# A change to a kernel

A Trainium2 kernel in Tile for eight cores. Each change is traced through the code before it is run; then its result is given, and at the end why.

## The inputs

From the reference program:

~~~python
kernel_name = 'mk_seq_postln_d2_jaxref_r8_36e66a'
~~~

The reference program's inputs, by name, type and shape, before any split over the cores:

~~~text
L0_attn_x: bfloat16 [4, 512, 512]
L0_attn_Wqkv: bfloat16 [512, 384]
L0_attn_bqkv: bfloat16 [384]
L0_attn_Wo: bfloat16 [128, 512]
L0_attn_bo: bfloat16 [512]
L0_ffn_gate_w: bfloat16 [2048, 512]
L0_ffn_gate_scale: bfloat16 [2048, 1]
L0_ffn_up_w: bfloat16 [2048, 512]
L0_ffn_up_scale: bfloat16 [2048, 1]
L0_ffn_down_w: bfloat16 [512, 2048]
L0_ffn_down_scale: bfloat16 [512, 1]
L1_attn_Wqkv: bfloat16 [512, 384]
L1_attn_bqkv: bfloat16 [384]
L1_attn_Wo: bfloat16 [128, 512]
L1_attn_bo: bfloat16 [512]
L1_ffn_w1: bfloat16 [1376, 512]
L1_ffn_w2: bfloat16 [1376, 512]
L1_ffn_w3: bfloat16 [512, 1376]
~~~

## The kernel

This version passes the check below.

~~~python
import math
import concourse.bass as bass
from concourse import mybir
from concourse.masks import make_identity
A = mybir.AluOpType
AF = mybir.ActivationFunctionType
AX = mybir.AxisListType
BF = mybir.dt.bfloat16
F32 = mybir.dt.float32
I16 = mybir.dt.int16
I32 = mybir.dt.int32
EIGHT = ("core_a", "core_b", "hbm")
NF4 = [-1.0, -0.6961928009986877, -0.5250730514526367, -0.39491748809814453, -0.28444138169288635,
       -0.18477343022823334, -0.09105003625154495, 0.0, 0.07958029955625534, 0.16093020141124725,
       0.24611230194568634, 0.33791524171829224, 0.44070982933044434, 0.5626170039176941,
       0.7229568362236023, 1.0]
BOUNDS = [(a + b) * 0.5 for a, b in zip(NF4[:-1], NF4[1:])]
NSCALE = 32766.0
def _bf(v):
    import numpy as np
    u = np.array([v], np.float32).view(np.uint32).astype(np.uint64)
    u = ((u + 0x7FFF + ((u >> 16) & 1)) >> 16) << 16
    return float(u.astype(np.uint32).view(np.float32)[0])
def _chain(codes):
    steps, acc = [], 0.0
    for c in codes:
        d = _bf(_bf(c) - acc)
        steps.append(d)
        acc = _bf(acc + d)
    return steps
def input_shard_spec():
    return {
        "L0_attn_x": (("core_a", "core_b"), None, None),
        "L0_ffn_gate_w": (EIGHT, None),
        "L0_ffn_gate_scale": (EIGHT, None),
        "L0_ffn_up_w": (EIGHT, None),
        "L0_ffn_up_scale": (EIGHT, None),
        "L0_ffn_down_w": (None, EIGHT),
        "L1_ffn_w1": (None, EIGHT),
        "L1_ffn_w2": (None, EIGHT),
        "L1_ffn_w3": (EIGHT, None),
    }
def kernel(tc, ins, outs):
    nc = tc.nc
    E = mybir.EngineType
    pid = nc.partition_id()
    with tc.sbuf_pool(name="cst", bufs=1) as cp, tc.sbuf_pool(name="wk", bufs=2) as wk, tc.sbuf_pool(name="hp", bufs=1) as hp, \
            tc.psum_pool(name="ps", bufs=2) as ps, \
            tc.manual_schedule(engines={E.PE, E.Activation, E.DVE, E.Pool, E.SP}):
        _body(tc, nc, pid, ins, outs, cp, wk, hp, ps)
def _body(tc, nc, pid, ins, outs, cp, wk, hp, ps):
    V, S, P, T = nc.vector, nc.scalar, nc.gpsimd, nc.tensor
    half2 = (pid % 2) * 2
    pair0 = (pid // 2) * 2
    out = outs[0][:, :, :].rearrange("b s d -> (b s) d")
    G = [list(range(8))]
    SC = 1.0 / math.sqrt(128.0)
    def ct(shape, dt, name):
        return cp.tile(shape, dt, name=name)
    def bank(tag, dt=F32):
        return ps.tile([128, 512] if dt == F32 else [128, 1024], dt, name=tag, tag=tag)
    xa = ct([128, 4, 512], BF, "xa")
    x_d = ins["L0_attn_x"][0, :, :].rearrange("(h p j) c -> p h (j c)", h=2, p=128, j=2)
    gw = ct([128, 2, 512], BF, "gw")
    uw = ct([128, 2, 512], BF, "uw")
    dw = ct([128, 4, 256], BF, "dw")
    wqkv = [ct([128, 4, 384], BF, f"wqkv{l}") for l in range(2)]
    wo = [ct([128, 512], BF, f"wo{l}") for l in range(2)]
    bqkv = [ct([128, 3], BF, f"bqkv{l}") for l in range(2)]
    bob = [ct([128, 512], BF, f"bob{l}") for l in range(2)]
    gsc = ct([128, 3, 4], BF, "gsc")
    nf = ct([128, 33, 64], BF, "nf")
    part = ct([128, 3], F32, "part")
    pall = ct([128, 8, 3], F32, "pall")
    guT = [ct([128, 2, 4, 128], BF, f"guT{j}") for j in range(2)]
    guA = [ct([128, 8, 2, 4, 128], BF, f"guA{j}") for j in range(2)]
    dT = ct([128, 2, 512], BF, "dT")
    dA = ct([128, 8, 2, 512], BF, "dA")
    w12T = ct([128, 1376], BF, "w12T")
    w12A = ct([128, 8, 1376], BF, "w12A")
    w3A = ct([128, 8, 11, 64], BF, "w3A")
    kv = ct([128, 512], BF, "kv")
    kvA = ct([128, 8, 512], BF, "kvA")
    yo = [ct([128, 512], BF, f"yo{i}") for i in range(2)]
    g0 = guA[0][:].rearrange("p r m c h -> p (r m c h)")
    yA = [g0[:, 4096 * i:4096 * (i + 1)].rearrange("p (r d) -> p r d", r=8) for i in range(2)]
    shared = [pall, guA[0], guA[1], dA, w12A, w3A, kvA]
    with tc.collective(replica_groups=G, shared_outs=[t[:] for t in shared], sems=9) as cc:
        P.memset(nf[:, 10:11, :], 0.0)
        P.memset(nf[:, 21:22, :], 0.0)
        P.memset(nf[:, 32:33, :], 0.0)
        P.memset(gsc[:, 0:2, 2:4], 0.0)
        w3T = ct([128, 11, 64], BF, "w3T")
        P.memset(w3T[96:128, 10, :], 0.0)
        mhalf = ct([128, 1], F32, "mhalf")
        P.memset(mhalf[:], -0.5)
        ident = ct([128, 128], BF, "ident")
        make_identity(nc, ident[:])
        ones = ct([128, 128], F32, "ones")
        P.memset(ones[:], 1.0)
        bqf = [ct([128, 3], F32, f"bqf{l}") for l in range(2)]
        sp = ct([128, 3, 4], F32, "sp")
        sn = ct([128, 3, 4], F32, "sn")
        def load_wqkv(l):
            nc.sync.dma_start(out=wqkv[l][:], in_=ins[f"L{l}_attn_Wqkv"][:, :].rearrange("(k p) f -> p k f", p=128))
        def load_wo(l):
            nc.sync.dma_start(out=wo[l][:], in_=ins[f"L{l}_attn_Wo"][:, :])
            nc.sync.dma_start(out=bob[l][:], in_=ins[f"L{l}_attn_bo"][:].unsqueeze(0).to_broadcast([128, 512]))
        def load_b(l, eng):
            with nc.allow_non_contiguous_dma(reason="small bias"):
                eng.dma_start(out=bqkv[l][:], in_=ins[f"L{l}_attn_bqkv"][:].rearrange("(k p) -> p k", p=128))
        nc.sync.dma_start(out=gw[:], in_=ins["L0_ffn_gate_w"][:, :].rearrange("(j p) d -> p j d", p=128))
        nc.sync.dma_start(out=uw[:], in_=ins["L0_ffn_up_w"][:, :].rearrange("(j p) d -> p j d", p=128))
        nc.sync.dma_start(out=dw[:], in_=ins["L0_ffn_down_w"][:, :].rearrange("(b p) h -> p b h", p=128))
        nc.sync.dma_start(out=xa[:].rearrange("p (h j) c -> p h (j c)", h=2), in_=x_d)
        load_wqkv(0)
        with nc.allow_non_contiguous_dma(reason="small scales"):
            S.dma_start(out=gsc[:, 0, 0:2], in_=ins["L0_ffn_gate_scale"][:, :].rearrange("(j p) o -> p (j o)", p=128))
            S.dma_start(out=gsc[:, 1, 0:2], in_=ins["L0_ffn_up_scale"][:, :].rearrange("(j p) o -> p (j o)", p=128))
            S.dma_start(out=gsc[:, 2, 0:4], in_=ins["L0_ffn_down_scale"][:, :].rearrange("(j p) o -> p (j o)", p=128))
        load_b(0, S)
        load_wo(0)
        for w, key in ((0, "L1_ffn_w1"), (1, "L1_ffn_w2")):
            src = ins[key][:, :]
            nc.sync.dma_start(out=nf[:, 11 * w:11 * w + 10, :], in_=src[0:1280, :].rearrange("(p t) d -> p t d", t=10))
            nc.sync.dma_start(out=nf[0:96, 11 * w + 10, :], in_=src[1280:1376, :])
        w3f = ins["L1_ffn_w3"][:, :].rearrange("(pr two) h -> pr (two h)", two=2)
        for g in range(4):
            n = min(704, 2752 - 704 * g)
            nc.sync.dma_start(out=nf[32 * g:32 * g + 32, 22:33, :].rearrange("p a b -> p (a b)")[:, 0:n],
                              in_=w3f[:, 704 * g:704 * g + n])
        load_b(1, nc.sync)
        load_wqkv(1)
        load_wo(1)
        def evac_bias(dst, src, bias, eng):
            if eng == "s":
                S.activation(out=dst, in_=src, func=AF.Identity, bias=bias)
            else:
                V.tensor_scalar(out=dst, in0=src, scalar1=bias, scalar2=None, op0=A.add)
        def copy(dst, src, eng):
            if eng == "s":
                S.activation(out=dst, in_=src, func=AF.Copy)
            else:
                V.tensor_copy(dst, src)
        sems = list(cc.sems)
        def bcast(dst, src, rep, sizes=None):
            s = sems.pop(0)
            inc = cc.remote_dma_broadcast_einops(dst, src, remote_sem=s, repeat=rep, sizes=sizes)
            cc.wait_inc(s, inc, acquire=[dst])
        def nf4(b0, finish):
            nb, N = 11, 704
            src = nf[:, b0:b0 + nb, :]
            am = wk.tile([128, 11], F32, name="am")
            V.tensor_reduce(out=am[:], in_=src, axis=AX.X, op=A.max, apply_absolute_value=True)
            rc = wk.tile([128, 11], F32, name="rc")
            V.tensor_scalar(out=rc[:], in0=am[:], scalar1=1e-30, scalar2=1.0 / NSCALE, op0=A.max, op1=A.mult)
            rv = wk.tile([128, 11], F32, name="rv")
            V.reciprocal(rv[:], rc[:])
            yield 950
            ni = wk.tile([128, 704], I16, name="ni")
            V.tensor_tensor(out=ni[:].rearrange("p (a b) -> p a b", b=64), in0=src,
                            in1=rv[:].unsqueeze(2).to_broadcast([128, nb, 64]), op=A.mult)
            yield 800
            neg = list(zip(range(6, -1, -1), _chain(NF4[6::-1])))
            pos = list(zip(range(7, 15), _chain(NF4[8:])))
            nacc = pacc = None
            for k in range(8):
                if k < 7:
                    i, d = neg[k]
                    t = wk.tile([128, 704], BF, name="nt", bufs=5)
                    V.tensor_scalar(out=t[:], in0=ni[:], scalar1=BOUNDS[i] * NSCALE, scalar2=d, op0=A.is_le, op1=A.mult)
                    if nacc is None:
                        nacc = t
                    else:
                        a2 = wk.tile([128, 704], BF, name="na")
                        P.tensor_tensor(out=a2[:], in0=nacc[:], in1=t[:], op=A.add)
                        nacc = a2
                    yield 255
                i, d = pos[k]
                t = wk.tile([128, 704], BF, name="pa") if pacc is None else wk.tile([128, 704], BF, name="pt", bufs=1)
                V.tensor_scalar(out=t[:], in0=ni[:], scalar1=BOUNDS[i] * NSCALE, scalar2=d, op0=A.is_gt, op1=A.mult)
                if pacc is None:
                    pacc = t
                else:
                    a2 = wk.tile([128, 704], BF, name="pa")
                    V.tensor_tensor(out=a2[:], in0=pacc[:], in1=t[:], op=A.add)
                    pacc = a2
                yield 690
            yield 0
            finish(pacc, nacc, am)
            yield 1300
        def join(dst, pacc, nacc, am):
            sm = wk.tile([128, 704], BF, name="nsum", bufs=1)
            V.tensor_tensor(out=sm[:], in0=pacc[:], in1=nacc[:], op=A.add)
            V.tensor_tensor(out=dst, in0=sm[:].rearrange("p (a b) -> p a b", b=64),
                            in1=am[:].unsqueeze(2).to_broadcast([128, 11, 64]), op=A.mult)
        w12q = ct([128, 11, 2, 64], BF, "w12q")
        w3q = ct([128, 11, 64], BF, "w3q")
        w3o = ct([64, 1376], BF, "w3o")
        def finish12():
            for t0 in (0, 8):
                n = min(8, 11 - t0)
                pt = bank("tp", BF)
                cols = 0
                for t in range(t0, t0 + n):
                    r = 128 if t < 10 else 96
                    T.transpose(pt[:, cols:cols + r], w12q[0:r, t, :, :].rearrange("p a b -> p (a b)"), ident[0:r, 0:r])
                    cols += r
                S.activation(out=w12T[:, t0 * 128:t0 * 128 + cols], in_=pt[:, 0:cols], func=AF.Copy)
            bcast(w12A[:], w12T[:], "R (i q) f -> S (R q) i f", {"i": 8, "q": 16})
        def scatter3():
            w3qf = w3q[:].rearrange("p a b -> p (a b)")
            for g, f0, n, odd, h0 in ((0, 0, 704, 0, 0), (1, 0, 672, 0, 704), (1, 672, 32, 1, 0), (2, 0, 704, 1, 32), (3, 0, 640, 1, 736)):
                nc.sync.dma_start(out=w3o[odd:64:2, h0:h0 + n], in_=w3qf[32 * g:32 * g + 32, f0:f0 + n])
        def finish3():
            pt = bank("tp", BF)
            w3p = w3o[:, 0:1280].rearrange("o (p t) -> o t p", t=10)
            for t in range(11):
                if t < 10:
                    T.transpose(pt[:, t * 64:(t + 1) * 64], w3p[:, t, :], ident[0:64, 0:64])
                else:
                    T.transpose(pt[0:96, t * 64:(t + 1) * 64], w3o[:, 1280:1376], ident[0:64, 0:64])
            S.activation(out=w3T[:, 0:10, :].rearrange("p a b -> p (a b)"), in_=pt[:, 0:640], func=AF.Copy)
            S.activation(out=w3T[0:96, 10, :], in_=pt[0:96, 640:704], func=AF.Copy)
            bcast(w3A[:].rearrange("p r t o -> p r (t o)"), w3T[:].rearrange("p t o -> p (t o)"), "R p f -> S p R f")
        def nf4_all():
            yield from nf4(0, lambda p, n, a: join(w12q[:, :, 0, :], p, n, a))
            yield from nf4(11, lambda p, n, a: join(w12q[:, :, 1, :], p, n, a))
            finish12()
            yield 10
            yield from nf4(22, lambda p, n, a: join(w3q[:], p, n, a))
            scatter3()
            yield 4000
            finish3()
            yield 10
        gen = nf4_all()
        def fill(budget):
            while budget > 0:
                c = next(gen, None)
                if c is None:
                    return
                budget -= c
        scr = hp.tile([128, 1024], BF, name="da")
        S.activation(out=scr[:], in_=gw[:].rearrange("p a b -> p (a b)"), func=AF.Abs, accum_out=part[:, 0:1])
        V.tensor_reduce(out=part[:, 1:2], in_=uw[:].rearrange("p a b -> p (a b)"), axis=AX.X, op=A.add,
                        apply_absolute_value=True)
        scr2 = hp.tile([128, 1024], BF, name="db")
        S.activation(out=scr2[:], in_=dw[:].rearrange("p a b -> p (a b)"), func=AF.Abs, accum_out=part[:, 2:3])
        bcast(pall[:].rearrange("p r k -> p r k"), part[:], "R p k -> S p R k")
        V.tensor_copy(sp[:], gsc[:])
        V.tensor_scalar(out=sn[:], in0=gsc[:], scalar1=-1.0, scalar2=None, op0=A.mult)
        V.tensor_copy(bqf[0][:], bqkv[0][:])
        xT = ct([128, 4, 512], BF, "xT")
        for cpair in range(2):
            pt = bank("tp", BF)
            for ci in range(2):
                c = cpair * 2 + ci
                for k in range(4):
                    T.transpose(pt[:, ci * 512 + k * 128: ci * 512 + (k + 1) * 128], xa[:, k, c * 128:(c + 1) * 128], ident[:])
            copy(xT[:, cpair * 2:cpair * 2 + 2, :].rearrange("p a b -> p (a b)"), pt[:], "vs"[cpair])
        red = ct([128, 3], F32, "red")
        V.tensor_reduce(out=red[:], in_=pall[:].rearrange("p r k -> p k r"), axis=AX.X, op=A.add)
        tp = bank("o")
        T.matmul(tp[:, 0:3], lhsT=ones[:], rhs=red[:], start=True, stop=True)
        thr = ct([128, 2, 3], F32, "thr")
        k7 = 0.7 / (2048.0 * 512.0)
        V.tensor_scalar(out=thr[:, 0, :], in0=tp[:, 0:3], scalar1=k7, scalar2=None, op0=A.mult)
        V.tensor_scalar(out=thr[:, 1, :], in0=tp[:, 0:3], scalar1=-k7, scalar2=None, op0=A.mult)
        def ternary(dst_p, dst_n, src, m, col):
            V.tensor_scalar(out=dst_p, in0=src, scalar1=thr[:, 0, m:m + 1], scalar2=sp[:, m, col:col + 1], op0=A.is_gt, op1=A.mult)
            V.tensor_scalar(out=dst_n, in0=src, scalar1=thr[:, 1, m:m + 1], scalar2=sn[:, m, col:col + 1], op0=A.is_lt, op1=A.mult)
        def gu_piece(j):
            for m, w in ((0, gw), (1, uw)):
                a = wk.tile([128, 512], BF, name="ta")
                b = wk.tile([128, 512], BF, name="tb")
                ternary(a[:], b[:], w[:, j, :], m, j)
                pt = bank("tp")
                for c in range(4):
                    T.matmul(pt[:, c * 128:(c + 1) * 128], lhsT=a[:, c * 128:(c + 1) * 128], rhs=ident[:], start=True, stop=False)
                    T.matmul(pt[:, c * 128:(c + 1) * 128], lhsT=b[:, c * 128:(c + 1) * 128], rhs=ident[:], start=False, stop=True)
                S.activation(out=guT[j][:, m, :, :].rearrange("p a b -> p (a b)"), in_=pt[:], func=AF.Copy)
            bcast(guA[j][:].rearrange("p r m c h -> p r (m c h)"), guT[j][:].rearrange("p m c h -> p (m c h)"),
                  "R p f -> S p R f")
        def d_piece():
            da = hp.tile([128, 4, 256], BF, name="da")
            db = hp.tile([128, 4, 256], BF, name="db")
            for b4 in range(4):
                ternary(da[:, b4, :], db[:, b4, :], dw[:, b4, :], 2, b4)
            for j in range(2):
                pt = bank("tp")
                for b4 in range(4):
                    T.matmul(pt[:, b4 * 128:(b4 + 1) * 128], lhsT=da[:, b4, j * 128:(j + 1) * 128], rhs=ident[:], start=True, stop=False)
                    T.matmul(pt[:, b4 * 128:(b4 + 1) * 128], lhsT=db[:, b4, j * 128:(j + 1) * 128], rhs=ident[:], start=False, stop=True)
                S.activation(out=dT[:, j, :], in_=pt[:], func=AF.Copy)
            bcast(dA[:].rearrange("p r j o -> p r (j o)"), dT[:].rearrange("p j o -> p (j o)"), "R p f -> S p R f")
        def bias_row(l):
            bp = bank("o")
            T.matmul(bp[:], lhsT=bqkv[l][:, 2:3].to_broadcast([128, 128]), rhs=wo[l][:], start=True, stop=True)
            b = ct([128, 512], F32, f"bo{l}")
            V.tensor_tensor(out=b[:], in0=bp[:], in1=bob[l][:], op=A.add)
            return b
        def scores(l, i, keys):
            sc = bank("o")
            T.matmul(sc[:], lhsT=QT[l][:, i * 128:(i + 1) * 128], rhs=keys, start=True, stop=True)
            nm = wk.tile([128, 1], F32, name=f"nm{i}")
            mx = wk.tile([128, 1], F32, name=f"mx{i}")
            V.tensor_reduce(out=mx[:], in_=sc[:], axis=AX.X, op=A.max)
            V.tensor_scalar(out=nm[:], in0=mx[:], scalar1=-SC, scalar2=None, op0=A.mult)
            pr = hp.tile([128, 512], BF, name=f"pr{i}")
            sm = wk.tile([128, 1], F32, name=f"sm{i}")
            S.activation(out=pr[:], in_=sc[:], func=AF.Exp, bias=nm[:], scale=SC, accum_out=sm[:])
            return pr, sm
        def probsT(pr, i, eng):
            pt = bank("tp", BF)
            for k in range(4):
                T.transpose(pt[:, k * 128:(k + 1) * 128], pr[:, k * 128:(k + 1) * 128], ident[:])
            pT = hp.tile([128, 4, 128], BF, name=f"pT{i}")
            copy(pT[:].rearrange("p a b -> p (a b)"), pt[:, 0:512], eng)
            return pT
        def pv_wo(l, i, pT, vals, eng):
            op = bank("u")
            for k in range(4):
                T.matmul(op[:, 0:128], lhsT=vals(k), rhs=pT[:, k, :], start=k == 0, stop=k == 3)
            oT = wk.tile([128, 128], BF, name=f"oT{i}")
            copy(oT[:], op[:, 0:128], eng)
            wp = bank("g")
            T.matmul(wp[:], lhsT=oT[:], rhs=wo[l][:], start=True, stop=True)
            return wp
        def residual(wp, sm, xb, i):
            ri = wk.tile([128, 1], F32, name=f"ri{i}")
            V.reciprocal(ri[:], sm[:])
            y = hp.tile([128, 512], F32, name=f"y{i}")
            V.scalar_tensor_tensor(out=y[:], in0=wp[:], scalar=ri[:], in1=xb[:, i, :], op0=A.mult, op1=A.add)
            return y
        def layernorm(y, dst, i, view=lambda a: a):
            st = wk.tile([128, 6], F32, name=f"st{i}")
            V.bn_stats(out=st[:], in_=y[:])
            mv = wk.tile([128, 2], F32, name=f"mv{i}")
            V.bn_aggr(out=mv[:], in_=st[:])
            ve = wk.tile([128, 1], F32, name=f"ve{i}")
            V.tensor_scalar(out=ve[:], in0=mv[:, 1:2], scalar1=1e-5, scalar2=None, op0=A.add)
            rs = wk.tile([128, 1], F32, name=f"rs{i}")
            P.tensor_tensor(out=rs[:], in0=ve[:], in1=mhalf[:], op=A.pow)
            V.tensor_scalar(out=dst, in0=view(y[:]), scalar1=mv[:, 0:1], scalar2=rs[:], op0=A.subtract, op1=A.mult)
        def transposed(src, dst, i, eng):
            pt = bank("tp", BF)
            for c in range(4):
                T.transpose(pt[:, c * 128:(c + 1) * 128], src[:, c * 128:(c + 1) * 128], ident[:])
            copy(dst[:, :, i * 128:(i + 1) * 128], pt[:, 0:512].rearrange("p (a b) -> p a b", a=4), eng)
        def gate_up(tiles, gl, ul, xTt, hid, n0=0, nt=256, budget=0):
            gp, up = bank("g"), bank("u")
            rows = tiles[0][1]
            for dstp, wl in ((gp, gl), (up, ul)):
                for n, (t, _) in enumerate(tiles):
                    for c in range(4):
                        T.matmul(dstp[0:rows, n * nt:(n + 1) * nt], lhsT=wl(t, c, rows), rhs=xTt[:, c, n0:n0 + nt],
                                 start=c == 0, stop=c == 3)
            N = len(tiles) * nt
            sg = wk.tile([128, 512], BF, name="sg")
            S.activation(out=sg[0:rows, 0:N], in_=gp[0:rows, 0:N], func=AF.Silu)
            t = tiles[0][0]
            V.tensor_tensor(out=hid[0:rows, t:t + len(tiles), n0:n0 + nt], in0=up[0:rows, 0:N].rearrange("p (a b) -> p a b", b=nt),
                            in1=sg[0:rows, 0:N].rearrange("p (a b) -> p a b", b=nt), op=A.mult)
            fill(budget)
        KT = ct([128, 512], BF, "KT0")
        QT = [ct([128, 256], BF, f"QT{l}") for l in range(2)]
        V0 = ct([128, 4, 128], BF, "V0")
        kp = bank("g")
        for c in range(4):
            T.matmul(kp[:], lhsT=wqkv[0][:, c, 128:256], rhs=xT[:, c, :], start=c == 0, stop=c == 3)
        evac_bias(KT[:], kp[:], bqf[0][:, 1:2], "s")
        qp = bank("u")
        for c in range(4):
            T.matmul(qp[:], lhsT=wqkv[0][:, c, 0:128], rhs=xT[:, c, :], start=c == 0, stop=c == 3)
        gu_piece(0)
        V.tensor_scalar(out=QT[0][:].rearrange("p (a b) -> p a b", a=2), in0=qp[:].rearrange("p (a b) -> p a b", a=4)[:, bass.ds(half2, 2), :],
                        scalar1=bqf[0][:, 0:1], scalar2=None, op0=A.add)
        gu_piece(1)
        vp = bank("g")
        for k in range(4):
            for c in range(4):
                T.matmul(vp[:, k * 128:(k + 1) * 128], lhsT=xT[:, c, k * 128:(k + 1) * 128],
                         rhs=wqkv[0][:, c, 256:384], start=c == 0, stop=c == 3)
        S.activation(out=V0[:].rearrange("p a b -> p (a b)"), in_=vp[:], func=AF.Copy)
        bo0 = bias_row(0)
        pr0, sm0 = scores(0, 0, KT[:])
        pr1, sm1 = scores(0, 1, KT[:])
        xb = hp.tile([128, 2, 512], F32, name="xb", tag="xb")
        P.tensor_tensor(out=xb[:], in0=xa[:, bass.ds(half2, 2), :], in1=bo0[:].unsqueeze(1).to_broadcast([128, 2, 512]), op=A.add)
        pT0 = probsT(pr0, 0, "v")
        pT1 = probsT(pr1, 1, "s")
        wp0 = pv_wo(0, 0, pT0, lambda k: V0[:, k, :], "v")
        wp1 = pv_wo(0, 1, pT1, lambda k: V0[:, k, :], "s")
        x1 = ct([128, 2, 512], BF, "x1")
        x1T = hp.tile([128, 4, 256], BF, name="x1T", tag="xTt")
        y0 = residual(wp0, sm0, xb, 0)
        layernorm(y0, x1[:, 0, :], 0)
        transposed(x1[:, 0, :], x1T, 0, "s")
        hid = hp.tile([128, 16, 256], BF, name="hid", tag="hid")
        def gu0(j, i):
            for t in (8 * j, 8 * j + 4):
                gate_up([(t + k, 128) for k in range(4)], lambda t, c, r: guA[t // 8][:, t % 8, 0, c, :],
                        lambda t, c, r: guA[t // 8][:, t % 8, 1, c, :], x1T, hid, n0=i * 128, nt=128, budget=1450)
        gu0(0, 0)
        y1 = residual(wp1, sm1, xb, 1)
        layernorm(y1, x1[:, 1, :], 1)
        transposed(x1[:, 1, :], x1T, 1, "s")
        d_piece()
        gu0(0, 1)
        gu0(1, 0)
        gu0(1, 1)
        V.tensor_copy(bqf[1][:], bqkv[1][:])
        x2 = ct([128, 2, 512], BF, "x2")
        x2T = hp.tile([128, 4, 256], BF, name="x2T", tag="xTt")
        kvb = {}
        def down0(i):
            dp = bank("o")
            for t in range(16):
                T.matmul(dp[:], lhsT=hid[:, t, i * 128:(i + 1) * 128], rhs=dA[:, t % 8, t // 8, :], start=t == 0, stop=t == 15)
            return dp
        def ln2(dp, i):
            y = hp.tile([128, 512], F32, name=f"y{i}")
            V.tensor_tensor(out=y[:], in0=dp[:], in1=x1[:, i, :], op=A.add)
            layernorm(y, x2[:, i, :], i)
        def kv_proj(i):
            s = slice(i * 128, (i + 1) * 128)
            kp = bank("g")
            for c in range(4):
                T.matmul(kp[:, 0:128], lhsT=wqkv[1][:, c, 128:256], rhs=x2T[:, c, s], start=c == 0, stop=c == 3)
            evac_bias(kv[:, s], kp[:, 0:128], bqf[1][:, 1:2], "s")
            vp = bank("u")
            for c in range(4):
                T.matmul(vp[:, 0:128], lhsT=x2T[:, c, s], rhs=wqkv[1][:, c, 256:384], start=c == 0, stop=c == 3)
            copy(kv[:, 256 + i * 128:384 + i * 128], vp[:, 0:128], "v")
        def q_proj(i):
            s = slice(i * 128, (i + 1) * 128)
            qp = bank("g")
            for c in range(4):
                T.matmul(qp[:, 0:128], lhsT=wqkv[1][:, c, 0:128], rhs=x2T[:, c, s], start=c == 0, stop=c == 3)
            evac_bias(QT[1][:, s], qp[:, 0:128], bqf[1][:, 0:1], "s")
        fill(1500)
        dp0 = down0(0)
        bo1 = bias_row(1)
        dp1 = down0(1)
        fill(1500)
        ln2(dp0, 0)
        fill(1500)
        transposed(x2[:, 0, :], x2T, 0, "s")
        kv_proj(0)
        q_proj(0)
        xb1 = hp.tile([128, 2, 512], F32, name="xb1", tag="xb")
        P.tensor_tensor(out=xb1[:, 0, :], in0=x2[:, 0, :], in1=bo1[:], op=A.add)
        ln2(dp1, 1)
        transposed(x2[:, 1, :], x2T, 1, "s")
        kv_proj(1)
        bcast(kvA[:], kv[:], "R p f -> S p R f")
        q_proj(1)
        P.tensor_tensor(out=xb1[:, 1, :], in0=x2[:, 1, :], in1=bo1[:], op=A.add)
        fill(2500)
        kvp = ct([128, 2, 512], BF, "kvp")
        V.tensor_copy(kvp[:], kvA[:, bass.ds(pair0, 2), :])
        keys = kvp[:, :, 0:256]
        vals = lambda k: kvp[:, k // 2, 256 + (k % 2) * 128:384 + (k % 2) * 128]
        pr0, sm0 = scores(1, 0, keys)
        pr1, sm1 = scores(1, 1, keys)
        pT0 = probsT(pr0, 0, "v")
        pT1 = probsT(pr1, 1, "s")
        wp0 = pv_wo(1, 0, pT0, vals, "v")
        wp1 = pv_wo(1, 1, pT1, vals, "s")
        x3 = ct([128, 2, 4, 8, 16], BF, "x3")
        x3T = hp.tile([128, 4, 256], BF, name="x3T", tag="xTt")
        p3 = lambda a: a.rearrange("p (R j q) -> p R j q", R=8, j=4)
        hid1 = hp.tile([128, 11, 256], BF, name="hid1", tag="hid")
        y0 = residual(wp0, sm0, xb1, 0)
        layernorm(y0, x3[:, 0].rearrange("p j R q -> p R j q"), 0, p3)
        transposed(x3[:, 0].rearrange("p j R q -> p (j R q)"), x3T, 0, "s")
        y1 = residual(wp1, sm1, xb1, 1)
        layernorm(y1, x3[:, 1].rearrange("p j R q -> p R j q"), 1, p3)
        def gu1(i):
            for tl in ([(t, 128) for t in range(0, 4)], [(t, 128) for t in range(4, 8)], [(8, 128), (9, 128)], [(10, 96)]):
                gate_up(tl, lambda t, c, r: w12A[:, c, t * 128:t * 128 + r], lambda t, c, r: w12A[:, 4 + c, t * 128:t * 128 + r],
                        x3T, hid1, n0=i * 128, nt=128, budget=600 if i == 0 else 0)
        outv = out.rearrange("(r p j) d -> p r j d", r=8, p=128, j=2)
        def down1(i):
            dp = bank("o")
            for t in range(11):
                r = 128 if t < 10 else 96
                T.matmul(dp[:], lhsT=hid1[0:r, t, i * 128:(i + 1) * 128], rhs=w3A[0:r, :, t, :], start=t == 0, stop=t == 10)
            y = hp.tile([128, 512], F32, name=f"y{i}")
            V.tensor_tensor(out=p3(y[:]), in0=p3(dp[:]), in1=x3[:, i].rearrange("p j R q -> p R j q"), op=A.add)
            layernorm(y, yo[i][:], i)
            bcast(yA[i], yo[i][:], "R p f -> S p R f")
            nc.sync.dma_start(out=outv[:, :, i, :], in_=yA[i])
        gu1(0)
        transposed(x3[:, 1].rearrange("p j R q -> p (j R q)"), x3T, 1, "s")
        fill(100000)
        gu1(1)
        down1(0)
        down1(1)
~~~

## The check

Each version is built for the chip and then run in the instruction-level simulator with its race detector on. The run must end, and the outputs must be finite and agree with the reference within bounds. A version can fail by a data race, a semaphore race, a deadlock, NaN or inf, wrong values, a read of memory that it has not written, or a refusal by the build. The simulator fills memory that was never written with NaN and refuses most reads of bytes that still belong to an earlier tile. Tile gives a tile its slot at its first write; tiles of one tag take their slots in the order in which the code first writes them, while other ready work may be reordered; a deadlock over slots is found when the kernel is built.

## Change 1, to the kernel above

~~~diff
--- before.py
+++ after.py
@@ -50,7 +50,7 @@
         _body(tc, nc, pid, ins, outs, cp, wk, hp, ps)
 def _body(tc, nc, pid, ins, outs, cp, wk, hp, ps):
     V, S, P, T = nc.vector, nc.scalar, nc.gpsimd, nc.tensor
-    half2 = (pid % 2) * 2
+    half = nc.sync.snap(nc.sync.partition_id() % 2) if hasattr(nc.sync, "snap") else nc.sync.partition_id() % 2
     pair0 = (pid // 2) * 2
     out = outs[0][:, :, :].rearrange("b s d -> (b s) d")
     G = [list(range(8))]
@@ -61,6 +61,7 @@
         return ps.tile([128, 512] if dt == F32 else [128, 1024], dt, name=tag, tag=tag)
     xa = ct([128, 4, 512], BF, "xa")
     x_d = ins["L0_attn_x"][0, :, :].rearrange("(h p j) c -> p h (j c)", h=2, p=128, j=2)
+    xv = xa[:].rearrange("p (h j) c -> p h (j c)", h=2)
     gw = ct([128, 2, 512], BF, "gw")
     uw = ct([128, 2, 512], BF, "uw")
     dw = ct([128, 4, 256], BF, "dw")
@@ -70,13 +71,14 @@
     bob = [ct([128, 512], BF, f"bob{l}") for l in range(2)]
     gsc = ct([128, 3, 4], BF, "gsc")
     nf = ct([128, 33, 64], BF, "nf")
-    part = ct([128, 3], F32, "part")
-    pall = ct([128, 8, 3], F32, "pall")
+    part = ct([128, 4], F32, "part")
+    pall = ct([128, 8, 4], F32, "pall")
+    zero = ct([128, 1], F32, "zero")
+    junk = ct([128, 1], BF, "junk")
     guT = [ct([128, 2, 4, 128], BF, f"guT{j}") for j in range(2)]
     guA = [ct([128, 8, 2, 4, 128], BF, f"guA{j}") for j in range(2)]
     dT = ct([128, 2, 512], BF, "dT")
     dA = ct([128, 8, 2, 512], BF, "dA")
-    w12T = ct([128, 1376], BF, "w12T")
     w12A = ct([128, 8, 1376], BF, "w12A")
     w3A = ct([128, 8, 11, 64], BF, "w3A")
     kv = ct([128, 512], BF, "kv")
@@ -85,7 +87,7 @@
     g0 = guA[0][:].rearrange("p r m c h -> p (r m c h)")
     yA = [g0[:, 4096 * i:4096 * (i + 1)].rearrange("p (r d) -> p r d", r=8) for i in range(2)]
     shared = [pall, guA[0], guA[1], dA, w12A, w3A, kvA]
-    with tc.collective(replica_groups=G, shared_outs=[t[:] for t in shared], sems=9) as cc:
+    with tc.collective(replica_groups=G, shared_outs=[t[:] for t in shared], sems=10) as cc:
         P.memset(nf[:, 10:11, :], 0.0)
         P.memset(nf[:, 21:22, :], 0.0)
         P.memset(nf[:, 32:33, :], 0.0)
@@ -98,6 +100,7 @@
         make_identity(nc, ident[:])
         ones = ct([128, 128], F32, "ones")
         P.memset(ones[:], 1.0)
+        V.memset(zero[:], 0.0)
         bqf = [ct([128, 3], F32, f"bqf{l}") for l in range(2)]
         sp = ct([128, 3, 4], F32, "sp")
         sn = ct([128, 3, 4], F32, "sn")
@@ -112,7 +115,8 @@
         nc.sync.dma_start(out=gw[:], in_=ins["L0_ffn_gate_w"][:, :].rearrange("(j p) d -> p j d", p=128))
         nc.sync.dma_start(out=uw[:], in_=ins["L0_ffn_up_w"][:, :].rearrange("(j p) d -> p j d", p=128))
         nc.sync.dma_start(out=dw[:], in_=ins["L0_ffn_down_w"][:, :].rearrange("(b p) h -> p b h", p=128))
-        nc.sync.dma_start(out=xa[:].rearrange("p (h j) c -> p h (j c)", h=2), in_=x_d)
+        nc.sync.dma_start(out=xv[:, 0:1, :], in_=x_d[:, bass.ds(half, 1), :])
+        nc.sync.dma_start(out=xv[:, 1:2, :], in_=x_d[:, bass.ds(1 - half, 1), :])
         load_wqkv(0)
         with nc.allow_non_contiguous_dma(reason="small scales"):
             S.dma_start(out=gsc[:, 0, 0:2], in_=ins["L0_ffn_gate_scale"][:, :].rearrange("(j p) o -> p (j o)", p=128))
@@ -147,20 +151,28 @@
             s = sems.pop(0)
             inc = cc.remote_dma_broadcast_einops(dst, src, remote_sem=s, repeat=rep, sizes=sizes)
             cc.wait_inc(s, inc, acquire=[dst])
-        def nf4(b0, finish):
-            nb, N = 11, 704
-            src = nf[:, b0:b0 + nb, :]
-            am = wk.tile([128, 11], F32, name="am")
-            V.tensor_reduce(out=am[:], in_=src, axis=AX.X, op=A.max, apply_absolute_value=True)
-            rc = wk.tile([128, 11], F32, name="rc")
-            V.tensor_scalar(out=rc[:], in0=am[:], scalar1=1e-30, scalar2=1.0 / NSCALE, op0=A.max, op1=A.mult)
-            rv = wk.tile([128, 11], F32, name="rv")
-            V.reciprocal(rv[:], rc[:])
-            yield 950
-            ni = wk.tile([128, 704], I16, name="ni")
-            V.tensor_tensor(out=ni[:].rearrange("p (a b) -> p a b", b=64), in0=src,
-                            in1=rv[:].unsqueeze(2).to_broadcast([128, nb, 64]), op=A.mult)
-            yield 800
+        am = ct([128, 33], F32, "am")
+        rv = ct([128, 33], F32, "rv")
+        actq = []
+        def fillA(n):
+            for _ in range(n):
+                if actq:
+                    actq.pop(0)()
+        def absmax():
+            V.tensor_reduce(out=am[:], in_=nf[:], axis=AX.X, op=A.max, apply_absolute_value=True)
+            V.tensor_scalar(out=rv[:], in0=am[:], scalar1=1e-30, scalar2=1.0 / NSCALE, op0=A.max, op1=A.mult)
+            V.reciprocal(rv[:], rv[:])
+        nis, done = {}, [0, 0, 0]
+        def scale_in(c):
+            nis[c] = wk.tile([128, 704], I16, name="ni")
+            def one(t):
+                S.activation(out=nis[c][:, t * 64:(t + 1) * 64], in_=nf[:, 11 * c + t, :], func=AF.Copy, scale=rv[:, 11 * c + t:11 * c + t + 1])
+                done[c] += 1
+            actq.extend([lambda t=t: one(t) for t in range(11)])
+        def nf4(c, dst, after):
+            while done[c] < 11:
+                fillA(1)
+            ni = nis[c]
             neg = list(zip(range(6, -1, -1), _chain(NF4[6::-1])))
             pos = list(zip(range(7, 15), _chain(NF4[8:])))
             nacc = pacc = None
@@ -186,28 +198,27 @@
                     V.tensor_tensor(out=a2[:], in0=pacc[:], in1=t[:], op=A.add)
                     pacc = a2
                 yield 690
-            yield 0
-            finish(pacc, nacc, am)
-            yield 1300
-        def join(dst, pacc, nacc, am):
+            fillA(len(actq))
             sm = wk.tile([128, 704], BF, name="nsum", bufs=1)
-            V.tensor_tensor(out=sm[:], in0=pacc[:], in1=nacc[:], op=A.add)
-            V.tensor_tensor(out=dst, in0=sm[:].rearrange("p (a b) -> p a b", b=64),
-                            in1=am[:].unsqueeze(2).to_broadcast([128, 11, 64]), op=A.mult)
-        w12q = ct([128, 11, 2, 64], BF, "w12q")
-        w3q = ct([128, 11, 64], BF, "w3q")
+            P.tensor_tensor(out=sm[:], in0=pacc[:], in1=nacc[:], op=A.add)
+            def one(t):
+                S.activation(out=dst(t), in_=sm[:, t * 64:(t + 1) * 64], func=AF.Copy, scale=am[:, 11 * c + t:11 * c + t + 1])
+            actq.extend([lambda t=t: one(t) for t in range(11)])
+            actq.extend(after)
+        wq = [ct([128, 11, 64], BF, f"wq{c}") for c in range(3)]
+        w3q = wq[2]
         w3o = ct([64, 1376], BF, "w3o")
-        def finish12():
-            for t0 in (0, 8):
-                n = min(8, 11 - t0)
-                pt = bank("tp", BF)
-                cols = 0
-                for t in range(t0, t0 + n):
-                    r = 128 if t < 10 else 96
-                    T.transpose(pt[:, cols:cols + r], w12q[0:r, t, :, :].rearrange("p a b -> p (a b)"), ident[0:r, 0:r])
-                    cols += r
-                S.activation(out=w12T[:, t0 * 128:t0 * 128 + cols], in_=pt[:, 0:cols], func=AF.Copy)
-            bcast(w12A[:], w12T[:], "R (i q) f -> S (R q) i f", {"i": 8, "q": 16})
+        wT = [ct([64, 1376], BF, f"wT{c}") for c in range(2)]
+        def finish12(c, t0, n):
+            pt = bank("tp", BF)
+            cols = 0
+            for t in range(t0, t0 + n):
+                r = 128 if t < 10 else 96
+                T.transpose(pt[0:64, cols:cols + r], wq[c][0:r, t, :], ident[0:r, 0:r])
+                cols += r
+            S.activation(out=wT[c][:, t0 * 128:t0 * 128 + cols], in_=pt[0:64, 0:cols], func=AF.Copy)
+        def send12(c):
+            bcast(w12A[:, 4 * c:4 * c + 4, :], wT[c][:], "R (i q) f -> S (R q) i f", {"i": 4, "q": 16})
         def scatter3():
             w3qf = w3q[:].rearrange("p a b -> p (a b)")
             for g, f0, n, odd, h0 in ((0, 0, 704, 0, 0), (1, 0, 672, 0, 704), (1, 672, 32, 1, 0), (2, 0, 704, 1, 32), (3, 0, 640, 1, 736)):
@@ -224,15 +235,12 @@
             S.activation(out=w3T[0:96, 10, :], in_=pt[0:96, 640:704], func=AF.Copy)
             bcast(w3A[:].rearrange("p r t o -> p r (t o)"), w3T[:].rearrange("p t o -> p (t o)"), "R p f -> S p R f")
         def nf4_all():
-            yield from nf4(0, lambda p, n, a: join(w12q[:, :, 0, :], p, n, a))
-            yield from nf4(11, lambda p, n, a: join(w12q[:, :, 1, :], p, n, a))
-            finish12()
-            yield 10
-            yield from nf4(22, lambda p, n, a: join(w3q[:], p, n, a))
-            scatter3()
-            yield 4000
-            finish3()
-            yield 10
+            for c in range(2):
+                yield from nf4(c, lambda t, c=c: wq[c][:, t, :],
+                               [lambda: None, lambda c=c: finish12(c, 0, 8), lambda c=c: (finish12(c, 8, 3), send12(c))])
+                if c == 0:
+                    scale_in(2)
+            yield from nf4(2, lambda t: wq[2][:, t, :], [scatter3])
         gen = nf4_all()
         def fill(budget):
             while budget > 0:
@@ -240,13 +248,15 @@
                 if c is None:
                     return
                 budget -= c
+        def flat(t):
+            return t.rearrange("p a b -> p (a b)")
         scr = hp.tile([128, 1024], BF, name="da")
-        S.activation(out=scr[:], in_=gw[:].rearrange("p a b -> p (a b)"), func=AF.Abs, accum_out=part[:, 0:1])
-        V.tensor_reduce(out=part[:, 1:2], in_=uw[:].rearrange("p a b -> p (a b)"), axis=AX.X, op=A.add,
-                        apply_absolute_value=True)
+        S.activation(out=scr[:], in_=flat(gw[:]), func=AF.Abs, accum_out=part[:, 0:1])
+        V.tensor_reduce(out=part[:, 1:2], in_=flat(uw[:]), axis=AX.X, op=A.add, apply_absolute_value=True)
         scr2 = hp.tile([128, 1024], BF, name="db")
-        S.activation(out=scr2[:], in_=dw[:].rearrange("p a b -> p (a b)"), func=AF.Abs, accum_out=part[:, 2:3])
-        bcast(pall[:].rearrange("p r k -> p r k"), part[:], "R p k -> S p R k")
+        S.activation(out=scr2[:, 0:512], in_=flat(dw[:, 0:2, :]), func=AF.Abs, accum_out=part[:, 2:3])
+        V.tensor_reduce(out=part[:, 3:4], in_=flat(dw[:, 2:4, :]), axis=AX.X, op=A.add, apply_absolute_value=True)
+        bcast(pall[:], part[:], "R p k -> S p R k")
         V.tensor_copy(sp[:], gsc[:])
         V.tensor_scalar(out=sn[:], in0=gsc[:], scalar1=-1.0, scalar2=None, op0=A.mult)
         V.tensor_copy(bqf[0][:], bqkv[0][:])
@@ -257,11 +267,21 @@
                 c = cpair * 2 + ci
                 for k in range(4):
                     T.transpose(pt[:, ci * 512 + k * 128: ci * 512 + (k + 1) * 128], xa[:, k, c * 128:(c + 1) * 128], ident[:])
-            copy(xT[:, cpair * 2:cpair * 2 + 2, :].rearrange("p a b -> p (a b)"), pt[:], "vs"[cpair])
-        red = ct([128, 3], F32, "red")
+                copy(xT[:, c, :], pt[:, ci * 512:(ci + 1) * 512], "vs"[ci])
+        KT = ct([128, 512], BF, "KT0")
+        QT = [ct([128, 256], BF, f"QT{l}") for l in range(2)]
+        V0 = ct([128, 4, 128], BF, "V0")
+        qp = bank("u")
+        for c in range(4):
+            T.matmul(qp[:, 0:256], lhsT=wqkv[0][:, c, 0:128], rhs=xT[:, c, 0:256], start=c == 0, stop=c == 3)
+        kp = bank("g")
+        for c in range(4):
+            T.matmul(kp[:], lhsT=wqkv[0][:, c, 128:256], rhs=xT[:, c, :], start=c == 0, stop=c == 3)
+        red = ct([128, 4], F32, "red")
         V.tensor_reduce(out=red[:], in_=pall[:].rearrange("p r k -> p k r"), axis=AX.X, op=A.add)
+        V.tensor_tensor(out=red[:, 2:3], in0=red[:, 2:3], in1=red[:, 3:4], op=A.add)
         tp = bank("o")
-        T.matmul(tp[:, 0:3], lhsT=ones[:], rhs=red[:], start=True, stop=True)
+        T.matmul(tp[:, 0:3], lhsT=ones[:], rhs=red[:, 0:3], start=True, stop=True)
         thr = ct([128, 2, 3], F32, "thr")
         k7 = 0.7 / (2048.0 * 512.0)
         V.tensor_scalar(out=thr[:, 0, :], in0=tp[:, 0:3], scalar1=k7, scalar2=None, op0=A.mult)
@@ -269,23 +289,27 @@
         def ternary(dst_p, dst_n, src, m, col):
             V.tensor_scalar(out=dst_p, in0=src, scalar1=thr[:, 0, m:m + 1], scalar2=sp[:, m, col:col + 1], op0=A.is_gt, op1=A.mult)
             V.tensor_scalar(out=dst_n, in0=src, scalar1=thr[:, 1, m:m + 1], scalar2=sn[:, m, col:col + 1], op0=A.is_lt, op1=A.mult)
-        def gu_piece(j):
-            for m, w in ((0, gw), (1, uw)):
-                a = wk.tile([128, 512], BF, name="ta")
-                b = wk.tile([128, 512], BF, name="tb")
-                ternary(a[:], b[:], w[:, j, :], m, j)
-                pt = bank("tp")
-                for c in range(4):
-                    T.matmul(pt[:, c * 128:(c + 1) * 128], lhsT=a[:, c * 128:(c + 1) * 128], rhs=ident[:], start=True, stop=False)
-                    T.matmul(pt[:, c * 128:(c + 1) * 128], lhsT=b[:, c * 128:(c + 1) * 128], rhs=ident[:], start=False, stop=True)
-                S.activation(out=guT[j][:, m, :, :].rearrange("p a b -> p (a b)"), in_=pt[:], func=AF.Copy)
+        tern = {}
+        def gu_tern(j, m):
+            a = wk.tile([128, 512], BF, name="ta")
+            b = wk.tile([128, 512], BF, name="tb")
+            ternary(a[:], b[:], (gw, uw)[m][:, j, :], m, j)
+            tern[j, m] = a, b
+        def gu_trans(j, m):
+            a, b = tern[j, m]
+            pt = bank("tp")
+            for c in range(4):
+                T.matmul(pt[:, c * 128:(c + 1) * 128], lhsT=a[:, c * 128:(c + 1) * 128], rhs=ident[:], start=True, stop=False)
+                T.matmul(pt[:, c * 128:(c + 1) * 128], lhsT=b[:, c * 128:(c + 1) * 128], rhs=ident[:], start=False, stop=True)
+            S.activation(out=guT[j][:, m, :, :].rearrange("p a b -> p (a b)"), in_=pt[:], func=AF.Copy)
+        def gu_send(j):
             bcast(guA[j][:].rearrange("p r m c h -> p r (m c h)"), guT[j][:].rearrange("p m c h -> p (m c h)"),
                   "R p f -> S p R f")
-        def d_piece():
-            da = hp.tile([128, 4, 256], BF, name="da")
-            db = hp.tile([128, 4, 256], BF, name="db")
-            for b4 in range(4):
-                ternary(da[:, b4, :], db[:, b4, :], dw[:, b4, :], 2, b4)
+        da = hp.tile([128, 4, 256], BF, name="da")
+        db = hp.tile([128, 4, 256], BF, name="db")
+        def d_tern(b4):
+            ternary(da[:, b4, :], db[:, b4, :], dw[:, b4, :], 2, b4)
+        def d_trans():
             for j in range(2):
                 pt = bank("tp")
                 for b4 in range(4):
@@ -332,7 +356,7 @@
             y = hp.tile([128, 512], F32, name=f"y{i}")
             V.scalar_tensor_tensor(out=y[:], in0=wp[:], scalar=ri[:], in1=xb[:, i, :], op0=A.mult, op1=A.add)
             return y
-        def layernorm(y, dst, i, view=lambda a: a):
+        def layernorm(y, dst, i, view=lambda a: a, mid=0):
             st = wk.tile([128, 6], F32, name=f"st{i}")
             V.bn_stats(out=st[:], in_=y[:])
             mv = wk.tile([128, 2], F32, name=f"mv{i}")
@@ -341,13 +365,14 @@
             V.tensor_scalar(out=ve[:], in0=mv[:, 1:2], scalar1=1e-5, scalar2=None, op0=A.add)
             rs = wk.tile([128, 1], F32, name=f"rs{i}")
             P.tensor_tensor(out=rs[:], in0=ve[:], in1=mhalf[:], op=A.pow)
+            fill(mid)
             V.tensor_scalar(out=dst, in0=view(y[:]), scalar1=mv[:, 0:1], scalar2=rs[:], op0=A.subtract, op1=A.mult)
         def transposed(src, dst, i, eng):
             pt = bank("tp", BF)
             for c in range(4):
                 T.transpose(pt[:, c * 128:(c + 1) * 128], src[:, c * 128:(c + 1) * 128], ident[:])
             copy(dst[:, :, i * 128:(i + 1) * 128], pt[:, 0:512].rearrange("p (a b) -> p a b", a=4), eng)
-        def gate_up(tiles, gl, ul, xTt, hid, n0=0, nt=256, budget=0):
+        def gate_up(tiles, gl, ul, xTt, hid, n0=0, nt=256, budget=0, na=0):
             gp, up = bank("g"), bank("u")
             rows = tiles[0][1]
             for dstp, wl in ((gp, gl), (up, ul)):
@@ -362,20 +387,16 @@
             V.tensor_tensor(out=hid[0:rows, t:t + len(tiles), n0:n0 + nt], in0=up[0:rows, 0:N].rearrange("p (a b) -> p a b", b=nt),
                             in1=sg[0:rows, 0:N].rearrange("p (a b) -> p a b", b=nt), op=A.mult)
             fill(budget)
-        KT = ct([128, 512], BF, "KT0")
-        QT = [ct([128, 256], BF, f"QT{l}") for l in range(2)]
-        V0 = ct([128, 4, 128], BF, "V0")
-        kp = bank("g")
-        for c in range(4):
-            T.matmul(kp[:], lhsT=wqkv[0][:, c, 128:256], rhs=xT[:, c, :], start=c == 0, stop=c == 3)
+            fillA(na)
         evac_bias(KT[:], kp[:], bqf[0][:, 1:2], "s")
-        qp = bank("u")
-        for c in range(4):
-            T.matmul(qp[:], lhsT=wqkv[0][:, c, 0:128], rhs=xT[:, c, :], start=c == 0, stop=c == 3)
-        gu_piece(0)
-        V.tensor_scalar(out=QT[0][:].rearrange("p (a b) -> p a b", a=2), in0=qp[:].rearrange("p (a b) -> p a b", a=4)[:, bass.ds(half2, 2), :],
-                        scalar1=bqf[0][:, 0:1], scalar2=None, op0=A.add)
-        gu_piece(1)
+        for m in range(2):
+            gu_tern(0, m)
+        evac_bias(QT[0][:], qp[:, 0:256], bqf[0][:, 0:1], "v")
+        for m in range(2):
+            gu_trans(0, m)
+        gu_send(0)
+        pr0, sm0 = scores(0, 0, KT[:])
+        pr1, sm1 = scores(0, 1, KT[:])
         vp = bank("g")
         for k in range(4):
             for c in range(4):
@@ -383,29 +404,40 @@
                          rhs=wqkv[0][:, c, 256:384], start=c == 0, stop=c == 3)
         S.activation(out=V0[:].rearrange("p a b -> p (a b)"), in_=vp[:], func=AF.Copy)
         bo0 = bias_row(0)
-        pr0, sm0 = scores(0, 0, KT[:])
-        pr1, sm1 = scores(0, 1, KT[:])
         xb = hp.tile([128, 2, 512], F32, name="xb", tag="xb")
-        P.tensor_tensor(out=xb[:], in0=xa[:, bass.ds(half2, 2), :], in1=bo0[:].unsqueeze(1).to_broadcast([128, 2, 512]), op=A.add)
+        for i in range(2):
+            P.tensor_tensor(out=xb[:, i, :], in0=xa[:, i, :], in1=bo0[:], op=A.add)
+        gu_tern(1, 0)
         pT0 = probsT(pr0, 0, "v")
+        gu_tern(1, 1)
         pT1 = probsT(pr1, 1, "s")
         wp0 = pv_wo(0, 0, pT0, lambda k: V0[:, k, :], "v")
-        wp1 = pv_wo(0, 1, pT1, lambda k: V0[:, k, :], "s")
+        gu_trans(1, 0)
+        gu_trans(1, 1)
+        gu_send(1)
+        wp1 = pv_wo(0, 1, pT1, lambda k: V0[:, k, :], "v")
+        S.activation(out=junk[:], in_=zero[:], func=AF.Silu)
         x1 = ct([128, 2, 512], BF, "x1")
         x1T = hp.tile([128, 4, 256], BF, name="x1T", tag="xTt")
         y0 = residual(wp0, sm0, xb, 0)
         layernorm(y0, x1[:, 0, :], 0)
         transposed(x1[:, 0, :], x1T, 0, "s")
+        y1 = residual(wp1, sm1, xb, 1)
+        layernorm(y1, x1[:, 1, :], 1)
+        for b4 in range(4):
+            d_tern(b4)
         hid = hp.tile([128, 16, 256], BF, name="hid", tag="hid")
         def gu0(j, i):
             for t in (8 * j, 8 * j + 4):
                 gate_up([(t + k, 128) for k in range(4)], lambda t, c, r: guA[t // 8][:, t % 8, 0, c, :],
-                        lambda t, c, r: guA[t // 8][:, t % 8, 1, c, :], x1T, hid, n0=i * 128, nt=128, budget=1450)
+                        lambda t, c, r: guA[t // 8][:, t % 8, 1, c, :], x1T, hid, n0=i * 128, nt=128, budget=1450, na=5)
+        absmax()
+        scale_in(0)
+        scale_in(1)
+        fillA(11)
         gu0(0, 0)
-        y1 = residual(wp1, sm1, xb, 1)
-        layernorm(y1, x1[:, 1, :], 1)
         transposed(x1[:, 1, :], x1T, 1, "s")
-        d_piece()
+        d_trans()
         gu0(0, 1)
         gu0(1, 0)
         gu0(1, 1)
@@ -421,7 +453,7 @@
         def ln2(dp, i):
             y = hp.tile([128, 512], F32, name=f"y{i}")
             V.tensor_tensor(out=y[:], in0=dp[:], in1=x1[:, i, :], op=A.add)
-            layernorm(y, x2[:, i, :], i)
+            layernorm(y, x2[:, i, :], i, mid=500)
         def kv_proj(i):
             s = slice(i * 128, (i + 1) * 128)
             kp = bank("g")
@@ -438,18 +470,19 @@
             for c in range(4):
                 T.matmul(qp[:, 0:128], lhsT=wqkv[1][:, c, 0:128], rhs=x2T[:, c, s], start=c == 0, stop=c == 3)
             evac_bias(QT[1][:, s], qp[:, 0:128], bqf[1][:, 0:1], "s")
-        fill(1500)
         dp0 = down0(0)
         bo1 = bias_row(1)
+        S.activation(out=junk[:], in_=zero[:], func=AF.Exp)
+        fill(3500)
+        fillA(14)
         dp1 = down0(1)
-        fill(1500)
         ln2(dp0, 0)
-        fill(1500)
         transposed(x2[:, 0, :], x2T, 0, "s")
         kv_proj(0)
         q_proj(0)
         xb1 = hp.tile([128, 2, 512], F32, name="xb1", tag="xb")
         P.tensor_tensor(out=xb1[:, 0, :], in0=x2[:, 0, :], in1=bo1[:], op=A.add)
+        fill(1000)
         ln2(dp1, 1)
         transposed(x2[:, 1, :], x2T, 1, "s")
         kv_proj(1)
@@ -457,6 +490,7 @@
         q_proj(1)
         P.tensor_tensor(out=xb1[:, 1, :], in0=x2[:, 1, :], in1=bo1[:], op=A.add)
         fill(2500)
+        fillA(14)
         kvp = ct([128, 2, 512], BF, "kvp")
         V.tensor_copy(kvp[:], kvA[:, bass.ds(pair0, 2), :])
         keys = kvp[:, :, 0:256]
@@ -471,6 +505,7 @@
         x3T = hp.tile([128, 4, 256], BF, name="x3T", tag="xTt")
         p3 = lambda a: a.rearrange("p (R j q) -> p R j q", R=8, j=4)
         hid1 = hp.tile([128, 11, 256], BF, name="hid1", tag="hid")
+        S.activation(out=junk[:], in_=zero[:], func=AF.Silu)
         y0 = residual(wp0, sm0, xb1, 0)
         layernorm(y0, x3[:, 0].rearrange("p j R q -> p R j q"), 0, p3)
         transposed(x3[:, 0].rearrange("p j R q -> p (j R q)"), x3T, 0, "s")
@@ -479,7 +514,7 @@
         def gu1(i):
             for tl in ([(t, 128) for t in range(0, 4)], [(t, 128) for t in range(4, 8)], [(8, 128), (9, 128)], [(10, 96)]):
                 gate_up(tl, lambda t, c, r: w12A[:, c, t * 128:t * 128 + r], lambda t, c, r: w12A[:, 4 + c, t * 128:t * 128 + r],
-                        x3T, hid1, n0=i * 128, nt=128, budget=600 if i == 0 else 0)
+                        x3T, hid1, n0=i * 128, nt=128, budget=600 if i == 0 else 0, na=6)
         outv = out.rearrange("(r p j) d -> p r j d", r=8, p=128, j=2)
         def down1(i):
             dp = bank("o")
@@ -494,6 +529,8 @@
         gu1(0)
         transposed(x3[:, 1].rearrange("p j R q -> p (j R q)"), x3T, 1, "s")
         fill(100000)
+        fillA(100)
         gu1(1)
+        finish3()
         down1(0)
         down1(1)
~~~

### Trace

1. The diff by hunk.
   - `half` replaces `half2`: an SP value, `pid % 2`.
   - The `xa` load becomes two DMAs, own half into blocks 0 and 1, the other half into 2 and 3.
   - `part`, `pall` and `red` get 4 columns; `zero` and `junk` are new; `w12T` goes.
   - `sems` goes from 9 to 10.
   - NF4: one `absmax` over 33 blocks, scaling on ScalarE through the queue `actq`, final add on GpSimd, `wq`/`wT` per weight, two w12 sends, `finish3` moved.
   - `xT` is copied per half bank; q and k projections move up and share no bank.
   - `gu_piece` and `d_piece` are split; `residual(wp1)` moves before `gu0`.
   - Fill budgets, `mid` and `na` are new, as are dummy Silu/Exp activations.

2. Does the half swap alter meaning? `xv[:, 0:1, :] <- x_d[:, bass.ds(half, 1), :]` and `xv[:, 1:2, :] <- ...ds(1 - half, 1)`. For pid 3, half = 1: blocks 0,1 hold tokens of h = 1, blocks 2,3 those of h = 0. Queries take `xT[:, c, 0:256]`, the own half, and `xb` takes `xa[:, i, :]`, also the own half. K and V both come from the same permuted `xT`, so softmax sums the same pairs in another order. Both slices lie in 0..1 and together write all of `xa`. Values hold. Whether `1 - half` builds on a snapped value is not decided by the printed lines.

3. Sums for the ternary threshold. Column 2 covers `dw[:, 0:2, :]`, column 3 `dw[:, 2:4, :]`; `red[:, 2:3]` adds `red[:, 3:4]`, and the matmul reads `red[:, 0:3]`. All four columns of `part` are written before the send. The total equals the old one.

4. Semaphore count: pall, gu 0, gu 1, d, w12 twice, w3, kv, y twice = 10, equal to `sems=10`. Each `pop` serves one broadcast, in the same Python order on every core, so no increment is shared.

5. Do all w12 sends precede `gu1(0)`? One `nf4` yields 255, 690 seven times, then 690: 15 yields. `fill(1450)` takes 4 yields from a 255 (255+690+255+690). Fills 1 to 3 take 12, fill 4 takes the last 3. Fill 5 ends `nf4(0)`, starts `nf4(1)`; fill 8 reaches its 15th yield. `fill(3500)` ends `nf4(1)`, queues 14 items and takes 8 yields of `nf4(2)`. `fillA(14)` then empties the queue, `send12(1)` included. This stands before `gu1(0)`. Mid 500 takes 2 (10), `fill(1000)` 3 (13), mid 500 one (14), `fill(2500)` the 15th and the end; `fillA(14)` runs the 11 scalings and `scatter3`. `finish3` follows later, before `down1`. Closed.

6. The queue at the start. `scale_in(0)` and `scale_in(1)` queue 22; `fillA(11)` makes `done[0]` 11. The next three `fillA(5)` finish chunk 1. Fill 5 queues 14 and then 11 for chunk 2; four `fillA(5)` run 20 of 25, and the end of `nf4(1)` drains 5 by `fillA(len(actq))`. `done[2]` is 11 before `nf4(2)` reads `ni`. No read precedes its writer.

7. Slots. `ni` has 2: chunk 2's first write comes after the last emitted read of chunk 0. `nsum` has 1: chunk 0's eleven reads are queue items 1 to 11 of the 20 run before the next `nsum`. `ta`/`tb` have 2: `gu_tern(1, 0)` follows both `gu_trans(0, m)`. `da`/`db` replace `scr`/`scr2`, which have no later reader. No tile waits on a read that is issued behind it.

8. PSUM. `g`: kp, vp, wp0, wp1, each with its evacuation before the next claimant of its slot, and both residuals now precede `gu0`. `o`: tp, two scores, `bias_row`; later dp0, bp, dp1, with bp read at once. `copy(xT[:, c, :], pt[:, ci * 512:(ci + 1) * 512], "vs"[ci])` makes VectorE read half a bank while TensorE could transpose into the other half, and ScalarE read next. The Trainium skill's PSUM page says any two engines in one bank and quadrant collide, even on disjoint columns. Both touch the one tile `pt`, and the scheduling layer serializes same-bank pairs of two engines within a tensor. Closed.

9. w12 layout. Old partition w*64+d split as (i q) with i = 8, q = 16: w1 got i 0..3, w2 got 4..7. New `wT[c]` has 64 partitions, i = 4, destination `w12A[:, 4 * c:4 * c + 4, :]`. Same places. `wT[c]` columns: 8*128 = 1024 and then 352, to 1376, all written before `send12(c)`. Row 10 uses 0:96.

10. Operand legality. ScalarE takes scale as a [128,1] pointer (the Trainium skill on ScalarE), fp32 here, output int16 or bf16 in SBUF. GpSimd's new adds `sm` and `xb` have SBUF operands only. `junk` is never read; `zero` is memset first. Padding blocks give 0 times a finite 3.3e34 = 0.

11. Space, in bytes per partition. Large constants without the new tiles: 148928. `wq` 3*1408 = 4224 and `wT` 2*2752 = 5504: 158656. Work pool: nt 7040, ni/na/pa 8448, pt and nsum 2816, ta/tb 4096, sg 2048, oT 1024 = 25472. `hp`: 26624. Sum 210752. Small tiles at 32-byte padding: constants 928, work 1024. Total 212704. The SBUF page gives about 208 KiB usable, 212992. It fits only narrowly, so hidden small constants could matter; none is printed.

12. Remote reuse of `guA[0]` by `yA`: a peer sends y only after it has waited for every core's kv, and a core sends kv after its own `gu0` and `down0`, whose inputs depend on those reads. Moving w3 later does not weaken this.

13. Forecast: no fault found on order, values or slots. The riskiest new access is the split read of the `xT` transpose bank, closed by same-bank serialization on `pt`; the other new dependence, `w12A` before `gu1(0)`, closes through `fillA(14)` after `fill(3500)`. What is left is a build refusal, from the narrow slack or the register expression. A pass is the likelier result.

Verdict before the run: it passes the check (chance of passing: 70 in 100).

### Result

The version passed the check.

## Why change 1 passed

A near version read memory that it had not written, or went out of bounds:

~~~text
concourse.bass_interp.WorkerFailure: Worker process crashed during simulation: 1 (exit code 1), 3 (exit code 1), 6 (exit code 1), 7 (exit code 1)
Worker 1 raised RuntimeError: Attempt to read data for sbuf tensor ni_739 (id: 136) accessed memory that's potentially conflicting with
- ni_444 (line 167, id: 100)
(The other workers' errors are in this exception's `raised`, and on stderr.)
~~~

From that version to this one:

~~~diff
--- before.py
+++ after.py
@@ -163,11 +163,14 @@
             V.tensor_scalar(out=rv[:], in0=am[:], scalar1=1e-30, scalar2=1.0 / NSCALE, op0=A.max, op1=A.mult)
             V.reciprocal(rv[:], rv[:])
-        nis = {}
+        nis, done = {}, [0, 0, 0]
         def scale_in(c):
             nis[c] = wk.tile([128, 704], I16, name="ni")
             def one(t):
                 S.activation(out=nis[c][:, t * 64:(t + 1) * 64], in_=nf[:, 11 * c + t, :], func=AF.Copy, scale=rv[:, 11 * c + t:11 * c + t + 1])
+                done[c] += 1
             actq.extend([lambda t=t: one(t) for t in range(11)])
         def nf4(c, dst, after):
+            while done[c] < 11:
+                fillA(1)
             ni = nis[c]
             neg = list(zip(range(6, -1, -1), _chain(NF4[6::-1])))
@@ -196,4 +199,5 @@
                     pacc = a2
                 yield 690
+            fillA(len(actq))
             sm = wk.tile([128, 704], BF, name="nsum", bufs=1)
             P.tensor_tensor(out=sm[:], in0=pacc[:], in1=nacc[:], op=A.add)
~~~

The weakest place is `ni`, now filled block by block by ScalarE closures held in `actq` and read whole by `nf4`. The tag has two slots, so chunk 2 inherits chunk 0's slot.

After `fillA(11)` and three `fillA(5)`, chunks 0 and 1 are scaled. The fifth `fill(1450)` ends `nf4(0)`, queueing 14 entries, and `scale_in(2)` adds 11. Four `fillA(5)` run 20 of these 25: six blocks of chunk 2 are scaled, five are still queued.

`fill(3500)` then finishes `nf4(1)` and enters `nf4(2)`. In the near version nothing drains the queue there, so the first `V.tensor_scalar` over `ni[:]` reads columns 384 to 703 before any write is issued. Those bytes still belong to the earlier tile: the message says `ni_739` conflicts with `ni_444`, likely chunks 2 and 0.

In the passing version `fillA(len(actq))` at the end of `nf4(1)` issues the five. `while done[c] < 11: fillA(1)` would do the same at entry; either line alone suffices by the count (not run). With the writes issued first, Tile orders the read behind them.

The deciding rule, that most reads of bytes belonging to an earlier tile are refused, comes from the message and the description of the check; a read is not made to wait for a write not yet issued.

On a chip. No chip run of this version is shown, and a pass in the simulator leaves that open.

The trace in hindsight. The forecast was right. Step 6 decided it: "four `fillA(5)` run 20 of 25, and the end of `nf4(1)` drains 5 by `fillA(len(actq))`". The recount agrees: 14 + 11 = 25, and 11 of chunk 2 are scaled before `nf4(2)` reads. Step 7 gave the two-slot sharing of `ni`.

Step 13 ranked the split `xT` bank read first, while the near run shows the `ni` queue was the fragile place; step 6 had already closed it.

Step 2 left `1 - half` undecided and step 11 left only a narrow slack; the pass settles both for the build. The sums 148928, 25472, 26624 and 212704 recount correctly.

To carry over. When a tile's writers are deferred into a queue of closures drained by fixed counts, count the entries still queued when the reader is emitted. Check that a line forces the remainder out first, above all when the tile reuses an earlier tile's slot.
